# A change to a kernel

A Trainium2 kernel in Tile. Each change is traced through the code before it is run; then its result is given, and at the end why.

## The inputs

From the reference program:

~~~python
kernel_name = 'mk_decoder_postln_d1_seqx_r2_1d0daa'
~~~

The reference program's inputs, by name, type and shape:

~~~text
x: float32 [8, 224, 512]
ctx_768: float32 [8, 750, 384]
L0_attn_norm_w: float32 [512]
L0_attn_Wq: float32 [512, 1024]
L0_attn_Wkv: float32 [512, 2048]
L0_attn_Wo: float32 [1024, 512]
L0_attn_q_gamma: float32 [16, 64]
L0_attn_k_gamma: float32 [16, 64]
L0_xattn_Wq: float32 [512, 1024]
L0_xattn_Wk: float32 [384, 1024]
L0_xattn_Wv: float32 [384, 1024]
L0_xattn_Wo: float32 [1024, 512]
L0_xattn_bo: float32 [512]
L0_ffn_w_gate: float32 [2048, 512]
L0_ffn_w_up: float32 [2048, 512]
L0_ffn_w_down: float32 [512, 2048]
~~~

## The kernel

This version passes the check below. Parts that the changes do not touch are left out, as marked.

~~~python
from contextlib import ExitStack
from functools import partial
import concourse.bass as bass
import concourse.tile as tile
from concourse import mybir
from concourse._compat import with_exitstack
from concourse.masks import make_identity
F32 = mybir.dt.float32
BF16 = mybir.dt.bfloat16
AF = mybir.ActivationFunctionType
ALU = mybir.AluOpType
AX = mybir.AxisListType
# ... lines 13 to 19 left out
B, S, DIM = 8, 224, 512
SC, CD = 750, 384
HEADS, DH = 16, 64
INNER = HEADS * DH
HID = 2048
P = 128
Q32 = 32
KEYS = ((0, P), (P, S - P))
NT = len(KEYS)
NX = B * S // P
KD = DIM // P
KC = CD // P
NPAIR = HEADS // 2
CT = 125
NCT = SC // CT
HALF = SC // 2
NSUM = 5
QH = 4
NCHUNK = 4
CHUNK = DIM * HID // P // NCHUNK
PIECE = 1024
# ... lines 41 to 47 left out
def decoder_block(ctx: ExitStack, tc: tile.TileContext, a: dict, out: bass.AP):
# ... lines 49 to 64 left out
    ws = [wpool.tile([P, KD, INNER], F32, tag="w", name=n) for n in ("wq", "wk", "wv")]
# ... lines 66 to 69 left out
    norm_w = const.tile([P, KD, 1], F32, name="norm_w")
# ... lines 71 to 83 left out
    for i in range(4, NX // 2):
# ... lines 85 to 87 left out
    for i in range(NX // 2, NX):
        load_x(i)
    dram = ctx.enter_context(tc.tile_pool(name="dram", bufs=1, space=bass.MemoryType.DRAM))
    room = wpool.tile([P, KD * INNER], F32, tag="w", name="w_room")
# ... lines 92 to 119 left out
    room_steps = room_sums(0), room_sums(1)
# ... lines 121 to 129 left out
    def rsqrt(y, v):
        nc.gpsimd.tensor_tensor(
            y, v, mhalf.to_broadcast([P, v.shape[-1]]), ALU.pow
        )
    def statistics(y, mv, ve):
# ... lines 135 to 137 left out
        nc.vector.tensor_scalar(ve, mv[:, 1:2], LN_EPS, None, ALU.add)
    def layernorm(tiles):
        n = len(tiles)
        mv = stat.tile([P, n, 2], F32, tag=f"ln_mv{n}", name="ln_mv")
        ve = stat.tile([P, n, 1], F32, tag=f"ln_ve{n}", name="ln_ve")
        rs = stat.tile([P, n, 1], F32, tag=f"ln_rs{n}", name="ln_rs")
        for j, i in enumerate(tiles):
            statistics(x[i], mv[:, j, :], ve[:, j, :])
        rsqrt(rs[:, :, 0], ve[:, :, 0])
        def scale():
            for j, i in enumerate(tiles):
                nc.vector.tensor_scalar(
                    x[i], x[i], mv[:, j, 0:1], rs[:, j, :], ALU.subtract, ALU.mult
                )
        return scale
# ... lines 153 to 159 left out
    needs = [
        range(-(-S * b // P), -(-S * (b + 1) // P)) for b in range(B)
    ]
    completes = [range(S * b // P, S * (b + 1) // P) for b in range(B)]
# ... lines 164 to 171 left out
    def project_out(ps, oT, w, i, name, pairs=(0, NPAIR), mm=None):
        if pairs[0] == 0:
            mm = ps.tile([P, DIM], F32, tag="mm", name=name)
        c = i * P % (2 * S)
        n = min(P, 2 * S - c)
        for k in range(*pairs):
            for at, row, m in ((c, 0, n), (0, n, P - n)):
                if m:
                    nc.tensor.matmul(
                        mm[row : row + m, :],
                        lhsT=oT[:, k, at : at + m],
# ... lines 183 to 187 left out
    def half_products(product, a, b, sums_a, sums_b, dest, parts, acc, third=None, fill=None):
        def filling(n):
            for _ in range(n if fill else 0):
                fill.pop(0)()
        between = bool(fill)
        (a11, a12), (_, a22) = a
        (b11, _), (b21, b22) = b
# ... lines 195 to 220 left out
        if between:
            nc.gpsimd.tensor_tensor(c22, c22, u4, ALU.add)
            nc.scalar.copy(c11, z_)
            nc.gpsimd.tensor_tensor(c11, c11, m1, ALU.add)
        else:
            nc.gpsimd.tensor_tensor(c11, c11, m1, ALU.add)
            nc.gpsimd.tensor_tensor(c22, c22, u4, ALU.add)
# ... lines 228 to 231 left out
        nc.vector.tensor_tensor(c21, w_, u2, ALU.add)
# ... lines 233 to 237 left out
    G = 2 * S
    NG = B // 2
    NS = NG * NPAIR
    NB = S // Q32
    TAIL = G % P
    first = [-(-G * g // P) for g in range(NG + 1)]
    closed = [range(G * g // P, G * (g + 1) // P) for g in range(NG)]
    opened = [range(first[g], first[g + 1]) for g in range(NG)]
    with tc.tile_pool(name="a_sb", bufs=2) as sb, tc.tile_pool(
        name="a_mm", bufs=3, space=PSUM
    ) as ps_mm, tc.tile_pool(name="a_sc", bufs=2, space=PSUM) as ps_sc, tc.tile_pool(
        name="a_ov", bufs=1, space=PSUM
    ) as ps_ov, tc.manual_schedule(engines=ENGINES):
        xnT = sb.tile([P, KD, 2 * G], F32, name="xnT", bufs=1)
        rms = stat.tile([P, NX], F32, name="rms", bufs=1)
        rms_rs = stat.tile([P, NX], F32, name="rms_rs", bufs=1)
        sums_x = sb.tile([P, 4, KD // 2, S], F32, name="x_sums", bufs=1)
        work = room.rearrange("p (s i k n) -> p s i k n", s=4, i=4, n=P)
        sums_qk = dram.tile([P, NPAIR, 4, KD // 2, P], F32, name="qk_sums")
        trs, mms = {}, {}
        xn, qk, sq_qk, inv, v, oT, rcs = {}, {}, {}, {}, {}, {}, {}
# ... lines 259 to 261 left out
        def square(i):
            sq = sb.tile([P, DIM], BF16, name="sq_x", bufs=1)
            nc.scalar.activation(sq, x[i], AF.Square, accum_out=rms[:, i : i + 1])
        def rms_norms(i0, i1):
            r = rms[:, i0:i1]
            nc.vector.tensor_scalar(r, r, 1.0 / DIM, RMS_EPS, ALU.mult, ALU.add)
            rsqrt(rms_rs[:, i0:i1], r)
        def scale_x(i, eng=None):
            xn[i] = sb.tile([P, DIM], F32, name="xn")
            rs = rms_rs[:, i : i + 1]
            if eng is None:
                nc.scalar.activation(xn[i], x[i], AF.Identity, scale=rs)
            else:
                eng.tensor_scalar(xn[i], x[i], rs, None, ALU.mult)
        def transpose_xn(i):
            y = xn.pop(i)
            trs[i] = tr = ps_mm.tile([P, KD, P], F32, tag="mm", name="tr_x")
            for k in range(KD):
                nc.tensor.transpose(tr[:, k, :], y[:, k * P : (k + 1) * P], ident)
        def copy_xn(i):
            c = i * P % (2 * G)
            nc.vector.tensor_tensor(
                xnT[:, :, c : c + P], trs.pop(i), norm_w.to_broadcast([P, KD, P]),
                ALU.mult,
# ... lines 286 to 289 left out
        def block_qk(m, w, cols):
# ... lines 291 to 298 left out
            for k in range(KD):
                nc.tensor.matmul(
# ... lines 301 to 304 left out
                    stop=(k == KD - 1),
# ... lines 306 to 309 left out
        def sum_weights(hp, i):
            q, k = ([w[:, 2 * kh : 2 * kh + 2, hp * P : (hp + 1) * P] for kh in range(2)]
                for w in (wq, wk))
            t = [work[:, hp % 4, j] for j in range(4)]
            y, p, r = (
                (t[0], k[0], q[0]), (t[1], k[1], t[0]), (t[2], k[1], k[0]), (t[3], q[1], t[1]),
            )[i]
            nc.gpsimd.tensor_tensor(y, p, r, ALU.subtract)
            if i == 3:
                nc.sync.dma_start(out=sums_qk[:, hp], in_=work[:, hp % 4])
# ... lines 320 to 325 left out
        def sum_input(g, i):
            (a11, a12), (a21, a22) = input_blocks(g)
            t = [sums_x[:, j] for j in range(4)]
            y, p, q, op = (
                (t[0], a21, a22, ALU.add),
# ... lines 331 to 375 left out
        def head_norms(m):
            quarter = sb.tile([P, 4 * NB], F32, name="nm_q", bufs=1)
            nc.vector.tensor_reduce(
                quarter, sq_qk[m].rearrange("p w (b c) -> p (w b) c", c=Q32), AX.X, ALU.add,
                apply_transpose=True,
            )
            other = sb.tile([P, 4 * NB], F32, name="nm_o", bufs=1)
            for q in range(P // Q32):
                o = q ^ 1
                nc.vector.tensor_copy(
                    other[q * Q32 : (q + 1) * Q32], quarter[o * Q32 : (o + 1) * Q32]
                )
            nc.vector.tensor_tensor(quarter, quarter, other, ALU.add)
            nc.vector.tensor_scalar(quarter, quarter, 1e-24, None, ALU.max)
            inv[m] = sb.tile([P, 2, 2 * NB, 1], F32, name="nm_i")
            rsqrt(inv[m].rearrange("p w b o -> p (w b o)"), quarter)
        def scale_qk(m):
            rb, r = sq_qk.pop(m), inv.pop(m)
            for w in range(2):
                nc.vector.transpose(rb[:, w], r[:, w].to_broadcast([P, 2 * NB, Q32]))
            for w in range(2):
                nc.vector.scalar_tensor_tensor(
                    qk[m][:, w], qk[m][:, w], gscale[:, w, m % NPAIR, :], rb[:, w],
                    ALU.mult, ALU.mult,
                )
        def project_v(i, c):
            mm = ps_mm.tile([P, 512], F32, tag="mm", name="mm_v")
            at = i * P % (2 * G)
            for k in range(KD):
                nc.tensor.matmul(
# ... lines 406 to 409 left out
                    stop=(k == KD - 1),
# ... lines 411 to 415 left out
        def self_scores(m):
            qT, kT = qk[m][:, 0], qk[m][:, 1]
            scs = []
            for u in range(2):
                sc = ps_sc.tile([P, 2, 512], F32, tag="sc", name="sc_a")
                sc = sc[:, :, 0 : NT * S].rearrange("p j (t q) -> p j t q", t=NT)
                scs.append(sc)
                for kt, (k0, n) in enumerate(KEYS):
                    for j in range(2):
                        h0, c = j * DH, u * S
                        nc.tensor.matmul(
                            sc[:n, j, kt, :],
                            lhsT=kT[h0 : h0 + DH, c + k0 : c + k0 + n],
                            rhs=qT[h0 : h0 + DH, c : c + S],
# ... lines 430 to 433 left out
            for u in range(2):
                pr, sc = prs[u], scs[u]
                for y, f, by in ((sc, AF.Tanh, 1.0 / SOFTCLAMP), (pr, AF.Exp, SOFTCLAMP * SCALE)):
                    for kt, (_, n) in enumerate(KEYS):
                        calls.append(partial(
# ... lines 439 to 441 left out
        def inverse_sums(m):
            quarter = sb.tile([P, 2, 2, NB, NT, P // Q32], F32, name="sm_q", bufs=1)
            for u in range(2):
                nc.vector.tensor_reduce(
                    quarter[:, u, :, :, :, 0].rearrange("p j b t -> p j t b"),
                    prs[u].rearrange("p j t (b c) -> p j t b c", c=Q32),
                    AX.X, ALU.add, apply_transpose=True,
                )
                yield
            flat = quarter.rearrange("p u j b t g -> p (u j b t) g")
            for g in range(1, P // Q32):
                nc.vector.tensor_copy(
                    flat[:Q32, :, g], flat[g * Q32 : (g + 1) * Q32, :, 0]
                )
            tot = sb.tile([Q32, 2, 2, NB], F32, name="sm_t", bufs=1)
            nc.vector.tensor_reduce(
                tot.rearrange("p u j b -> p (u j b)"),
                quarter[:Q32].rearrange("p u j b t g -> p (u j b) (t g)"), AX.X, ALU.add,
            )
            isum = sb.tile([P, 2, 2 * NB, 1], F32, name="sm_i", bufs=1)
            for j in range(2):
                nc.vector.reciprocal(
                    isum[:Q32, j, :, 0].rearrange("p (u b) -> p u b", u=2), tot[:, :, j]
                )
            for g in range(1, P // Q32):
                nc.vector.tensor_copy(
                    isum[g * Q32 : (g + 1) * Q32, g // 2, :, 0],
                    isum[:Q32, g // 2, :, 0],
                )
            rcs[m] = sb.tile([P, 2, S], F32, name="rc_a", bufs=1)
            for j in range(2):
                half = slice(j * DH, (j + 1) * DH)
                nc.vector.transpose(
                    rcs[m][half].rearrange("p u q -> p (u q)"),
                    isum[half, j].to_broadcast([DH, 2 * NB, Q32]),
                )
            yield
        def self_values(m):
            g, hp = divmod(m, NPAIR)
            ov = ps_ov.tile([P, 2, 256], F32, name="ov_a")
            for u in range(2):
                vt, pr = v[2 * g + u, hp // 4], prs[u]
                for kt, (_, n) in enumerate(KEYS):
                    for j in range(2):
                        h0, c = j * DH, (2 * hp + j) % 8 * DH
                        nc.tensor.matmul(
                            ov[h0 : h0 + DH, u, :S],
                            lhsT=vt[:n, kt, c : c + DH],
# ... lines 490 to 493 left out
            ovs[m] = ov
        def weigh(m):
            g, hp = divmod(m, NPAIR)
            ov = ovs.pop(m)
            oT[m] = sb.tile([P, 2, S], F32, name="oT", bufs=14)
            nc.vector.tensor_tensor(oT[m], ov[:, :, :S], rcs.pop(m), ALU.mult)
            if g % 2 == 0:
                if hp == 0:
                    tails[g] = sb.tile([P, NPAIR, TAIL], F32, name="oT_tail", bufs=1)
                nc.gpsimd.tensor_copy(tails[g][:, hp, :], oT[m][:, 1, S - TAIL :])
        def self_output(g, i, hp0=0, hp1=NPAIR):
            if hp0 == 0:
                outs[i] = ps_mm.tile([P, DIM], F32, tag="mm", name="mm_o")
            mm = outs[i]
            at = i * P - g * G
            for hp in range(hp0, hp1):
                o = oT[g * NPAIR + hp].rearrange("p u q -> p (u q)")
# ... lines 511 to 524 left out
            nc.vector.tensor_tensor(x[i], mm, x[i], ALU.add)
            due.append(i)
        ctx_even = xw = None
        CTX = KC * SC + 4 * HALF
        contexts = {}
        def open_context(b, t):
            contexts[b] = (
                t[:, : KC * SC].rearrange("p (k r s) -> p k r s", k=KC, r=2),
                t[:, KC * SC :].rearrange("p (i s) -> p i s", i=4),
            )
        def load_context(b):
            nc.sync.dma_start(
                out=contexts[b][0].rearrange("p k r s -> p k (r s)"),
                in_=a["ctxT"][b].rearrange("(k p) s -> p k s", p=P),
            )
        def sum_context(b, i):
            c, s = contexts[b]
            y, p, q, op = (
                (s[:, 0], c[:, 0, 1], c[:, 1, 1], ALU.add),
                (s[:, 1], s[:, 0], c[:, 0, 0], ALU.subtract),
                (s[:, 2], c[:, 0, 0], c[:, 0, 1], ALU.subtract),
                (s[:, 3], c[:, 1, 0], s[:, 1], ALU.subtract),
            )[i]
            nc.gpsimd.tensor_tensor(y, p, q, op)
        def load_blocks(j, g):
            src = a[("xattn_Wk", "xattn_Wv")[j]].rearrange("(k p) n -> p k n", p=P)
            c = 2 * g * P
            nc.sync.dma_start(out=xw[:, j, 0:KC], in_=src[:, :, c : c + P])
            nc.sync.dma_start(
                out=xw[:, j, KC : KC + 2], in_=src[:, 1:KC, c + P : c + 2 * P]
            )
            nc.sync.dma_start(out=xw[:, j, KC + 2 :], in_=sums_w[:, j, g])
        tails, outs, due, scales, ovs = {}, {}, [], [], {}
# ... lines 558 to 560 left out
        for _ in range(20):
# ... lines 562 to 582 left out
        nc.vector.tensor_scalar(gscale, gam, 1.0, DH**0.5, ALU.add, ALU.mult)
        head_norms(0)
        for i in range(4):
# ... lines 586 to 588 left out
            sum_weights(2, i)
# ... lines 590 to 597 left out
        for m in range(NS):
            g, hp = divmod(m, NPAIR)
            ahead = opened[g + 1] if g + 1 < NG else ()
            if m > 0:
                self_values(m - 1)
            calls = self_scores(m)
            if m > 0:
                weigh(m - 1)
# ... lines 606 to 616 stand in the diff
                f()
            sums = inverse_sums(m)
            next(sums)
            if m + 1 < NS:
# ... lines 621 to 626 stand in the diff
            turned = ahead[hp - 2] if 2 <= hp < 2 + len(ahead) else None
            if turned is not None:
                transpose_xn(turned)
            if hp == 5 and ahead:
                if turned is not None:
                    copy_xn(turned)
                for i in range(4):
                    sum_input(g + 1, i)
# ... lines 635 to 640 left out
            if turned is not None and hp < 5:
# ... lines 642 to 644 left out
            scales.clear()
            for _ in sums:
                pass
# ... lines 648 to 654 left out
            if m == NPAIR - 1:
                stream = wpool.tile([P, 2, 7, KD // 2, P], F32, tag="w", name="w_slot")
                load_slot(m + 3)
                wo = load_w("attn_Wo", INNER // P, DIM)
# ... lines 659 to 663 left out
            if m == NS - 3:
                xw = wpool.tile([P, 2, KC + 2 + NSUM, P], F32, tag="w", name="xw")
                xwq = wpool.tile([P, KD, INNER], F32, tag="w", name="xattn_Wq")
                ctx_even = wpool.tile([P, CTX], F32, tag="w", name="ctx_even")
                open_context(0, ctx_even)
                load_context(0)
                load_blocks(0, 0)
# ... lines 671 to 673 left out
                load_blocks(1, 0)
            if m == NS - 1:
                for i in range(4):
                    sum_context(0, i)
        last = closed[NG - 1]
        for i in last[:2]:
            self_output(NG - 1, i, 0, NPAIR - 1)
        self_values(NS - 1)
        weigh(NS - 1)
        for i in last[:2]:
# ... lines 684 to 691 stand in the diff
    ternary = [dram.tile([P, NCHUNK, CHUNK], BF16, name=f"tern{i}") for i in range(3)]
    wdeq = const.tile([P, 3], F32, name="wdeq")
    rounder = const.tile([P, 1], F32, name="rounder")
    nc.vector.memset(rounder, ROUND)
    unrounder = const.tile([P, 1], F32, name="unrounder")
    nc.vector.memset(unrounder, -ROUND)
    ln_mv = const.tile([P, NX, 2], F32, name="ln_mvs")
    ln_ve = const.tile([P, NX, 1], F32, name="ln_ves")
    ln_rs = const.tile([P, NX, 1], F32, name="ln_rss")
    x_mx = const.tile([P, NX, 1], F32, name="x_mx")
    x_qs = const.tile([P, NX, 1], F32, name="x_qs")
    x_deq = const.tile([P, NX, 2], F32, name="x_deq")
    quant = ctx.enter_context(tc.tile_pool(name="quant", bufs=1, reuse_waits="tile"))
    xqTs = {}
    def roots(i0, i1):
        rsqrt(ln_rs[:, i0:i1, 0], ln_ve[:, i0:i1, 0])
    def normalise_x(i):
        nc.vector.tensor_scalar(
            x[i], x[i], ln_mv[:, i, 0:1], ln_rs[:, i, :], ALU.subtract, ALU.mult
        )
        nc.vector.tensor_reduce(
            x_mx[:, i, :], x[i], AX.X, ALU.max, apply_absolute_value=True
        )
    def row_scale(qs, mx):
        nc.vector.tensor_scalar(mx, mx, CLIP, None, ALU.max)
        nc.vector.reciprocal(qs, mx)
        nc.vector.tensor_scalar(qs, qs, 127.0, None, ALU.mult)
    def row_scales(i0, i1):
        mx = x_mx[:, i0:i1, 0]
        row_scale(x_qs[:, i0:i1, 0], mx)
        for j in range(2):
# ... lines 723 to 732 stand in the diff
    with tc.tile_pool(name="c_sb", bufs=2, reuse_waits="tile") as sb, tc.tile_pool(
        name="c_mm", bufs=7, space=PSUM, reuse_waits="tile"
    ) as ps_mm, tc.tile_pool(
        name="c_ov", bufs=1, space=PSUM, reuse_waits="tile"
    ) as ps_ov, tc.manual_schedule(engines=ENGINES):
        ctx_odd = sb.tile([P, CTX], F32, name="ctx_odd", bufs=1)
        for b in range(1, B):
            open_context(b, (ctx_even, ctx_odd)[b % 2])
        xwo = load_w("xattn_Wo", INNER // P, DIM)
        load_context(1)
        bo = sb.tile([P, DIM], F32, name="bo", bufs=1)
        nc.sync.dma_start(out=bo, in_=a["xattn_bo"].partition_broadcast(P))
        stage = sb.tile([P, 2, CHUNK], F32, name="w_stage", bufs=1)
# ... lines 746 to 752 stand in the diff
            name = ("w_gateT", "w_upT", "w_downT")[i]
            kk = (HID // P if i == 2 else KD) // NCHUNK
            nc.sync.dma_start(
                out=stage[:, s, :].rearrange("p (k n) -> p k n", k=kk),
                in_=a[name].rearrange("(k p) n -> p k n", p=P)[:, c * kk : (c + 1) * kk, :],
            )
        def weight_sum(i, c, s):
            nc.scalar.activation(
                stage[:, s, :], stage[:, s, :], AF.Abs, accum_out=parts[:, i, c : c + 1]
            )
        def weight_means():
            tot = ps_mm.tile([P, 3, NCHUNK], F32, tag="mm", name="w_tot")
            nc.tensor.matmul(
                tot.rearrange("p i c -> p (i c)"),
# ... lines 767 to 771 left out
            nc.vector.tensor_reduce(wmean, tot, AX.X, ALU.add)
            nc.vector.tensor_scalar(
                wmean, wmean, 1.0 / (DIM * HID), CLIP, ALU.mult, ALU.max
            )
            nc.vector.reciprocal(wscale, wmean)
            nc.vector.tensor_scalar(wdeq, wmean, 1.0 / 127.0, None, ALU.mult)
        def weight_round(i, c, s, h):
            piece = stage[:, s, h * PIECE : (h + 1) * PIECE]
# ... lines 780 to 785 left out
        def weight_store(i, c, s, h):
            piece = stage[:, s, h * PIECE : (h + 1) * PIECE]
            w = sb.tile([P, PIECE], BF16, name="w_t", bufs=1)
            nc.scalar.activation(w, piece, AF.Identity, bias=unrounder)
            nc.sync.dma_start(
                out=ternary[i][:, c, h * PIECE : (h + 1) * PIECE], in_=w
            )
        def load_ternary(i, k, n):
            w = wpool.tile([P, k, n], BF16, tag="w", name=f"ternary{i}")
            nc.sync.dma_start(
                out=w.rearrange("p k n -> p (k n)"),
                in_=ternary[i].rearrange("p c n -> p (c n)"),
            )
            return w
        def weight_steps():
            chunks = [(i, c) for i in range(3) for c in range(NCHUNK)]
            stage_chunk(*chunks[0], 0)
            for n, (i, c) in enumerate(chunks):
# ... lines 804 to 806 left out
                acts.append(partial(weight_sum, i, c, n % 2))
# ... lines 808 to 811 left out
            for n, (i, c) in enumerate(chunks):
                for h in range(CHUNK // PIECE):
# ... lines 814 to 819 left out
                    acts.append(lambda at=before: late.append(weight_round(*at)))
            yield
            weight_store(*before)
        def transpose_x(b):
            for i in needs[b]:
                tr = ps_mm.tile([P, KD, P], F32, tag="mm", name="tr_x1")
                for k in range(KD):
                    nc.tensor.transpose(
                        tr[:, k, :], x[i][:, k * P : (k + 1) * P], ident
                    )
                for pb, c, at, n in pieces(i):
                    if pb not in xT:
                        xT[pb] = sb.tile([P, KD, S], F32, name="xT")
                    nc.scalar.copy(xT[pb][:, :, c : c + n], tr[:, :, at : at + n])
        VN = QH * DH
        def products_kv(b, j, product, dest):
            c, sums = contexts[b]
            b11, b21, b31, b22, b32, t1, t2, t3, t4n, dif = (
                xw[:, j, i] for i in range(KC + 2 + NSUM)
            )
            like = lambda t: shaped(t, j)
            part = lambda name: like(sb.tile([P, HALF + 9], F32, name=name, bufs=1))
            return half_products(
                product,
                [[c[:, k, r] for k in range(2)] for r in range(2)],
                ((b11, None), (b21, b22)),
                [sums[:, i] for i in range(4)],
                (t1, t2, t3, t4n),
                dest,
                [part(n) for n in ("cm1", "cu2", "cu4")],
                [
                    like(ps_mm.tile([P, 512], F32, tag="mm", name=f"{'kv'[j]}_{n}"))
                    for n in ("x", "z", "w")
                ],
                (c[:, 2, 0], c[:, 2, 1], b31, b32, dif),
            )
        def shaped(t, j):
            if j == 0:
                return t[:, :HALF]
            return t[:CT, : NCT // 2 * P].rearrange("p (t n) -> p t n", n=P)
        def key_product(mm, c, w, start):
# ... lines 861 to 863 left out
        def value_product(mm, c, w, start):
            for t in range(NCT // 2):
                nc.tensor.matmul(
                    mm[:, t, :], lhsT=c[:, t * CT : (t + 1) * CT], rhs=w,
                    start=start and t == 0, stop=True, skip_group_check=True,
                )
        def queries(xT, hp):
            qT = sb.tile([P, S], F32, name="cqT")
            mm = ps_mm.tile([P, S], F32, tag="mm", name="mm_q")
            for k in range(KD):
                nc.tensor.matmul(
                    mm,
                    lhsT=xwq[:, k, hp * P : (hp + 1) * P],
                    rhs=xT[:, k, :],
                    start=(k == 0),
                    stop=(k == KD - 1),
# ... lines 880 to 888 stand in the diff
                    for j in range(2)
                ]
                for i in range(2):
                    ct = 2 * c2 + i
                    for j in range(2):
                        h0 = j * DH
                        nc.tensor.matmul(
                            sc[j][:, i, :],
                            lhsT=kT[h0 : h0 + DH, ct * CT : (ct + 1) * CT],
                            rhs=qT[h0 : h0 + DH, :],
                            start=True,
                            stop=True,
                        )
                for j in range(2):
                    nc.scalar.copy(pT[:, j, 2 * c2 : 2 * c2 + 2, :], sc[j])
                    if c2 > 0:
                        nc.vector.tensor_tensor(
                            m2[:, j], sc[j], pT[:, j, 0:2, :] if c2 == 1 else m2[:, j],
                            ALU.max,
                        )
# ... lines 909 to 940 stand in the diff
                    lo, hi = 1, 3
                elif last:
                    lo, hi = (0, 1) if g == 1 else (3, 4)
                own = slice(lo, hi)
                nc.vector.tensor_copy(
# ... lines 946 to 960 stand in the diff
                    pT[:, j],
                    nm[:CT, j]
                    .rearrange("p (o q) -> p o q", o=1)
# ... lines 964 to 996 stand in the diff
            )
        def cross_add(i):
            nc.gpsimd.tensor_tensor(x[i], x[i], bo, ALU.add)
            nc.vector.tensor_tensor(x[i], outs.pop(i), x[i], ALU.add)
            statistics(x[i], ln_mv[:, i, :], ln_ve[:, i, :])
# ... lines 1002 to 1099 stand in the diff
    ) as ps_mm, tc.tile_pool(
        name="f_dn", bufs=2, space=PSUM, reuse_waits="tile"
    ) as ps_dn, tc.manual_schedule(engines=ENGINES):
        hs, mhs, hqs, dns, deqs = {}, {}, {}, {}, {}
        NC = HID // 512
        END = NX - 1
        def gate_up(i, c):
            if c == 0:
                hs[i] = sb.tile([P, HID], F32, name="h")
                mhs[i] = stat.tile([P, NC], F32, name="mh_c")
            cols = slice(c * 512, (c + 1) * 512)
            acc = []
            for w in (wg, wu):
                mm = ps_mm.tile([P, 512], F32, tag="mm", name="mm_f")
                for k in range(KD):
                    nc.tensor.matmul(
# ... lines 1116 to 1119 left out
                        stop=(k == KD - 1),
                    )
                acc.append(mm)
            gate = sb.tile([P, 512], F32, name="gate", bufs=3)
            nc.scalar.activation(gate, acc[0], AF.Silu, scale=x_deq[:, i, 0:1])
            nc.vector.scalar_tensor_tensor(
                hs[i][:, cols], acc[1], x_deq[:, i, 1:2], gate, ALU.mult, ALU.mult
            )
            if i == END:
                nc.vector.tensor_reduce(
                    mhs[i][:, c : c + 1], hs[i][:, cols], AX.X, ALU.max,
                    apply_absolute_value=True,
                )
        def scale_h(i):
            mh = stat.tile([P, 1], F32, name="mh")
            nc.vector.tensor_reduce(
                mh, mhs[i] if i == END else hs[i], AX.X, ALU.max,
# ... lines 1137 to 1141 left out
            nc.vector.tensor_scalar(deq, wdeq[:, 2:3], mh, None, ALU.mult)
            deqs[i] = qs, deq
        HALF_H = HID // 2
        def round_h(i):
            h, (qs, _) = hs[i], deqs[i]
            q = hqs[i] = sb.tile([P, HID], BF16, name="hq_q")
            for part in (slice(0, HALF_H), slice(HALF_H, HID)):
# ... lines 1149 to 1157 left out
        def quantise_h(i):
            h, q = hs.pop(i), hqs[i]
# ... lines 1160 to 1162 left out
            hqT = sb.tile([P, HID // P, P], BF16, name="hqT", bufs=4)
            nc.sync.dma_start_transpose(out=hqT, in_=q)
            hqs[i] = hqT
        def quantise_end():
            h, (qs, _) = hs[END], deqs[END]
            q = hqs[END] = sb.tile([P, HID], BF16, name="hq_q")
# ... lines 1169 to 1171 left out
            nc.vector.tensor_scalar(
                h[:, :HALF_H], h[:, :HALF_H], qs, ROUND, ALU.mult, ALU.add
            )
            for part in (slice(0, HALF_H), slice(HALF_H, HID)):
# ... lines 1176 to 1178 left out
        def transpose_end():
            q = hqs[END]
            hqs[END] = hqT = sb.tile([P, HID // P, P], BF16, name="hqT", bufs=4)
# ... lines 1182 to 1187 left out
        def contract(i, parts=1):
            hqT = hqs.pop(i)
            n = DIM // parts
            dns[i] = [
# ... lines 1192 to 1194 left out
                for _ in range(parts)
            ]
            for c, dn in enumerate(dns[i]):
                for k in range(HID // P):
                    nc.tensor.matmul(
                        dn,
                        lhsT=hqT[:, k, :],
                        rhs=wd[:, k, c * n : (c + 1) * n],
                        start=(k == 0),
                        stop=(k == HID // P - 1),
                    )
        groups = ((0, 6), (6, 9), (9, 12), (12, END), (END, NX))
        ready = []
        def add(i):
            _, deq = deqs.pop(i)
            nc.vector.scalar_tensor_tensor(
                x[i], dns.pop(i)[0], deq, x[i], ALU.mult, ALU.add
            )
            statistics(x[i], ln_mv[:, i, :], ln_ve[:, i, :])
            for i0, i1 in groups:
                if i == i1 - 1:
                    roots(i0, i1)
                    ready.extend(range(i0, i1))
        def store(eng, n):
            for i in ready[:n]:
                eng.tensor_scalar(
                    x[i], x[i], ln_mv[:, i, 0:1], ln_rs[:, i, :], ALU.subtract, ALU.mult
# ... lines 1222 to 1224 left out
        def finish_end():
            _, deq = deqs.pop(END)
            halves = [x[END][:, c : c + DIM // 2] for c in range(0, DIM, DIM // 2)]
            st = stat.tile([P, 2, 6], F32, name="ln_st2", bufs=1)
            for c, (y, dn) in enumerate(zip(halves, dns.pop(END))):
                nc.vector.scalar_tensor_tensor(y, dn, deq, y, ALU.mult, ALU.add)
# ... lines 1231 to 1233 left out
            nc.vector.tensor_scalar(ln_ve[:, END, :], mv[:, 1:2], LN_EPS, None, ALU.add)
            rsqrt(rs, ln_ve[:, END, :])
            store(nc.vector, 1)
            for c, y in enumerate(halves):
                nc.vector.tensor_scalar(
                    y, y, mv[:, 0:1], rs, ALU.subtract, ALU.mult
                )
                nc.sync.dma_start(
                    out=x_out[END * P :, c * DIM // 2 : (c + 1) * DIM // 2], in_=y
                )
        LAG = 3
        for i in range(NX):
# ... lines 1246 to 1252 stand in the diff
                    round_h(i - 1)
                    quantise_h(i - 1)
                    store(nc.gpsimd, 3 if i > 10 else 2)
            scale_h(i)
            if i - LAG >= 0:
                contract(i - LAG)
            if i == 1:
                roots(NX - 3, NX)
            if i == 2:
                for t in range(NX - 3, NX):
                    normalise_x(t)
                row_scales(NX - 3, NX)
        quantise_end()
        contract(NX - 3)
        add(NX - 4)
        transpose_end()
        contract(NX - 2)
        add(NX - 3)
        store(nc.vector, 3)
        contract(END, 2)
        add(NX - 2)
# ... lines 1274 to 1278 left out
):
# ... lines 1280 to 1308 left out
    out = nc.dram_tensor("out", (B, S, DIM), F32, kind="ExternalOutput").ap()
# ... lines 1310 to 1313 left out
~~~

## The check

Each version is built for the chip and then run in the instruction-level simulator with its race detector on. The run must end, and the outputs must be finite and agree with the reference within bounds. A version can fail by a data race, a semaphore race, a deadlock, NaN or inf, wrong values, a read of memory that it has not written, or a refusal by the build. The simulator fills memory that was never written with NaN and refuses most reads of bytes that still belong to an earlier tile. Tile gives a tile its slot at its first write; tiles of one tag take their slots in the order in which the code first writes them, while other ready work may be reordered; a deadlock over slots is found when the kernel is built.

## Change 1, to the kernel above

~~~diff
--- before.py
+++ after.py
@@ -606,11 +606,6 @@
             for i in due:
                 scales.append(layernorm([i]))
             due.clear()
-            if m < NPAIR - 1:
-                for i in range(4):
-                    sum_weights((m + 3) % NPAIR, i)
-            for _ in range({10: 1, 11: 1, 12: 1, 13: 2, 15: 1, 16: 1, 17: 1, 18: 2}.get(m, 0)):
-                next(room_steps[m // 15])
             products = products_qk(m + 2, calls) if m + 2 < NS else iter(())
             next(products, None)
             for f in calls:
@@ -621,6 +616,11 @@
                 scale_qk(m + 1)
             for _ in products:
                 pass
+            if m < NPAIR - 1:
+                for i in range(4):
+                    sum_weights((m + 3) % NPAIR, i)
+            for _ in range({10: 1, 11: 1, 12: 1, 13: 2, 15: 1, 16: 1, 17: 1, 18: 2}.get(m, 0)):
+                next(room_steps[m // 15])
             next(sums)
             if m + 2 < NS:
                 square_qk(m + 2)
@@ -684,8 +684,8 @@
             self_output(NG - 1, i, NPAIR - 1)
         for i in last[2:]:
             self_output(NG - 1, i)
-        for i in due:
-            layernorm([i])()
+        for f in [layernorm([i]) for i in due]:
+            f()
     wmean = const.tile([P, 3], F32, name="wmean")
     wscale = const.tile([P, 3], F32, name="wscale")
     parts = const.tile([P, 3, NCHUNK], F32, name="w_parts")
@@ -723,10 +723,8 @@
             nc.vector.tensor_scalar(
                 x_deq[:, i0:i1, j], mx, wdeq[:, j : j + 1], None, ALU.mult
             )
-    def quantise_x(i):
-        r = quant.tile([P, DIM], F32, name="xq_r")
+    def quantise_x(i, r, q):
         nc.scalar.activation(r, x[i], AF.Identity, bias=rounder, scale=x_qs[:, i, :])
-        q = quant.tile([P, DIM], BF16, name="xq_q")
         nc.scalar.activation(q, r, AF.Identity, bias=unrounder)
         xqTs[i] = quant.tile([P, KD, P], BF16, name="xqT", bufs=3)
         nc.sync.dma_start_transpose(out=xqTs[i], in_=q)
@@ -746,7 +744,7 @@
         oT = sb.tile([P, NPAIR, 2 * S], F32, name="coT", bufs=1)
         mx = sb.tile([P, 2, S], F32, name="cmx", bufs=1)
         nc.vector.memset(mx, -3.0e38)
-        csm = sb.tile([P, 2, S], F32, name="csm", bufs=1)
+        csm = sb.tile([P, 2, 2, S], F32, name="csm", bufs=1)
         nc.vector.memset(csm, 0.0)
         xT = {}
         def stage_chunk(i, c, s):
@@ -880,9 +878,9 @@
                 )
             nc.scalar.activation(qT, mm, AF.Identity, scale=SCALE)
             return qT
-        def scores(kT, qT):
+        def scores(kT, qT, quarter):
             pT = sb.tile([CT, 2, NCT, S], F32, name="cpT")
-            m2 = sb.tile([CT, 2, 2, S], F32, name="cm2", bufs=1)
+            m2 = sb.tile([P, 2, 2, S], F32, tag="cm2", name="cm2", bufs=1)[:CT]
             for c2 in range(NCT // 2):
                 sc = [
                     ps_mm.tile([CT, 2, S], F32, tag="mm", name=f"sc_c{j}")
@@ -909,32 +907,41 @@
             nc.vector.tensor_tensor(
                 mx[:CT], m2[:, :, 0, :], m2[:, :, 1, :], ALU.max
             )
+            nc.vector.tensor_reduce(
+                quarter, mx.rearrange("p j (b c) -> p (j b) c", c=Q32), AX.X, ALU.max,
+                apply_transpose=True,
+            )
             return pT
-        def across(first, last):
-            kinds = slice(1 if last else 0, 1 if first else 2)
-            quarter = sb.tile([P, 2, 2 * NB], F32, name="mx_r", bufs=1)
-            for k, y, op in ((0, mx, ALU.max), (1, csm, ALU.add))[kinds]:
+        def across(quarter, first, last):
+            kinds = slice(2 if last else 0, 2 if first else 4)
+            if not first:
                 nc.vector.tensor_reduce(
-                    quarter[:, k], y.rearrange("p j (b c) -> p (j b) c", c=Q32), AX.X, op,
+                    quarter[:, 2:].rearrange("p u n -> p (u n)"),
+                    csm.rearrange("p u j (b c) -> p (u j b) c", c=Q32), AX.X, ALU.add,
                     apply_transpose=True,
                 )
-            side = sb.tile([Q32, 2, 2 * NB, P // Q32], F32, name="mx_s", bufs=1)
+            side = sb.tile([Q32, 4, 2 * NB, P // Q32], F32, name="mx_s", bufs=1)
             for g in range(P // Q32):
                 nc.vector.tensor_copy(
                     side[:, kinds, :, g], quarter[g * Q32 : (g + 1) * Q32, kinds]
                 )
-            res = sb.tile([P, 4, NB, 1], F32, name="mx_n")
+            res = sb.tile([P, 4, 2 * NB, 1], F32, name="mx_n", bufs=1)
             if not last:
                 nc.vector.tensor_reduce(
-                    res[:Q32, 1:3, :, 0].rearrange("p j b -> p (j b)"), side[:, 0], AX.X,
-                    ALU.max, negate=True,
+                    res[:Q32, 1:3, :, 0].rearrange("p u n -> p (u n)"),
+                    side[:, 0:2].rearrange("p u n g -> p (u n) g"), AX.X, ALU.max,
+                    negate=True,
                 )
             if not first:
-                tot = sb.tile([Q32, 2, NB], F32, name="mx_t", bufs=1)
+                tot = sb.tile([Q32, 2, 2, NB], F32, name="mx_t", bufs=1)
                 nc.vector.tensor_reduce(
-                    tot.rearrange("p j b -> p (j b)"), side[:, 1], AX.X, ALU.add
-                )
-                nc.vector.reciprocal(res[:Q32, 0:4:3, :, 0], tot)
+                    tot.rearrange("p u j b -> p (u j b)"),
+                    side[:, 2:4].rearrange("p u n g -> p (u n) g"), AX.X, ALU.add,
+                )
+                for j in range(2):
+                    nc.vector.reciprocal(
+                        res[:Q32, 3 * j, :, 0].rearrange("p (u b) -> p u b", u=2), tot[:, :, j]
+                    )
             for g in range(1, P // Q32):
                 lo, hi = (0, 3) if g == 1 else (1, 4)
                 if first:
@@ -946,15 +953,14 @@
                     res[g * Q32 : (g + 1) * Q32, own, :, 0], res[:Q32, own, :, 0]
                 )
             return res
-        def negated_maxima(res):
+        def negated_maxima(res, u):
             nm = ps_mm.tile([P, 2, S], F32, tag="mm", name="mx_b")
             nc.vector.transpose(
                 nm.rearrange("p j q -> p (j q)"),
-                res[:, 1:3].rearrange("p j b o -> p (j b) o").to_broadcast([P, 2 * NB, Q32]),
+                res[:, 1 + u].to_broadcast([P, 2 * NB, Q32]),
             )
             return nm
-        def exponentials(pT, nm):
-            psum = csm[:CT]
+        def less_maxima(pT, nm):
             for j in range(2):
                 nc.vector.tensor_tensor(
                     pT[:, j],
@@ -964,33 +970,41 @@
                     .to_broadcast([CT, NCT, S]),
                     ALU.add,
                 )
+        def exponentials(pT, u):
+            psum = csm[:CT, u]
+            for j in range(2):
                 nc.scalar.activation(pT[:, j], pT[:, j], AF.Exp)
                 half = sb.tile([CT, NCT // 2, S], F32, name="csh", bufs=1)
                 nc.gpsimd.tensor_tensor(half, pT[:, j, 0:3], pT[:, j, 3:6], ALU.add)
                 nc.gpsimd.tensor_tensor(psum[:, j], half[:, 0], half[:, 1], ALU.add)
                 nc.gpsimd.tensor_tensor(psum[:, j], psum[:, j], half[:, 2], ALU.add)
-        def weighted(hp, pT, v):
-            ov = ps_ov.tile([P, S], F32, name="ov_c")
-            for ct in range(NCT):
-                for j in range(2):
-                    h0, hq = j * DH, (2 * hp + j) % QH
-                    nc.tensor.matmul(
-                        ov[h0 : h0 + DH, :],
-                        lhsT=v[:, ct, hq * DH : (hq + 1) * DH],
-                        rhs=pT[:, j, ct, :],
-                        start=(ct == 0),
-                        stop=(ct == NCT - 1),
-                    )
+        def weighted(d, pTs, v):
+            ov = ps_ov.tile([P, 2, 256], F32, name="ov_c")
+            for u in range(2):
+                for ct in range(NCT):
+                    for j in range(2):
+                        h0, hq = j * DH, 2 * u + j
+                        nc.tensor.matmul(
+                            ov[h0 : h0 + DH, u, :S],
+                            lhsT=v[:, ct, hq * DH : (hq + 1) * DH],
+                            rhs=pTs[u][:, j, ct, :],
+                            start=(ct == 0),
+                            stop=(ct == NCT - 1),
+                        )
             return ov
-        def normalise(b, hp, ov, res):
-            rc = sb.tile([P, S], F32, name="rc_c", bufs=1)
+        def normalise(d, ov, res):
+            b, hp = units[2 * d]
+            rc = sb.tile([P, 2, 2, S], F32, tag="cm2", name="rc_c", bufs=1)[:, 0]
             for j in range(2):
                 half = slice(j * DH, (j + 1) * DH)
                 nc.vector.transpose(
-                    rc[half], res[half, 3 * j].to_broadcast([DH, NB, Q32])
+                    rc[half].rearrange("p u q -> p (u q)"),
+                    res[half, 3 * j].to_broadcast([DH, 2 * NB, Q32]),
                 )
             c = b % 2 * S
-            nc.vector.tensor_tensor(oT[:, hp, c : c + S], ov, rc, ALU.mult)
+            nc.vector.tensor_tensor(
+                oT[:, hp : hp + 2, c : c + S], ov[:, :, :S], rc, ALU.mult
+            )
         def cross_project(i, k0, k1):
             outs[i] = project_out(
                 ps_mm, oT, xwo, i, "mm_co", (k0, k1), outs.get(i)
@@ -1002,98 +1016,128 @@
         def cross_finish(i):
             cross_project(i, 0, NPAIR)
             cross_add(i)
+        def quantise_first(i):
+            quantise_x(
+                i,
+                sb.tile([P, 2, 2, S], F32, tag="cm2", name="xq_r", bufs=1)
+                .rearrange("p i j q -> p (i j q)")[:, :DIM],
+                sb.tile([P, PIECE], BF16, tag="w_t", name="xq_q", bufs=1)[:, :DIM],
+            )
         norm_at = {}
         for n, i0, i1 in ((4 * NPAIR + 2, 0, 7), (7 * NPAIR + 1, 7, NX - 3)):
             norm_at[n] = (roots, i0, i1)
             for i in range(i0, i1):
                 norm_at[n + 1 + i - i0] = (normalise_x, i)
             norm_at[n + 1 + i1 - i0] = (row_scales, i0, i1)
-        norm_at[6 * NPAIR] = (quantise_x, 0)
-        norm_at[6 * NPAIR + 1] = (quantise_x, 1)
+        norm_at[6 * NPAIR] = (quantise_first, 0)
+        norm_at[6 * NPAIR + 2] = (quantise_first, 1)
         units = [(b, hp) for b in range(B) for hp in range(NPAIR)]
+        ND = len(units) // 2
         steps = weight_steps()
-        kq, vs, outs = {}, {}, {}
+        outs = {}
         late, acts, spare = [], [], []
-        def turn_products(n):
-            if n % 2:
-                d = (n + 1) // 2
-                if d >= len(units) // 2:
-                    return iter(())
-                kT = sb.tile([P, 2, SC], F32, name="ckT", bufs=1)
-                for i in range(2):
-                    kq[n + 1 + i] = kT[:, i]
-                return products_kv(
-                    units[n + 1][0], 0, key_product,
-                    lambda r, c: kT[:, c, r * HALF : (r + 1) * HALF],
-                )
-            v = vs[n // 2] = sb.tile([CT, NCT, VN], F32, name="cv", bufs=1)
-            return products_kv(
-                units[n][0], 1, value_product,
+        VN = QH * DH
+        def turn_keys(d):
+            kT = sb.tile([P, 2, SC], F32, name="ckT", bufs=1)
+            return kT, products_kv(
+                units[2 * d][0], 0, key_product,
+                lambda r, c: kT[:, c, r * HALF : (r + 1) * HALF],
+            )
+        def turn_values(d):
+            v = sb.tile([CT, NCT, VN], F32, name="cv", bufs=1)
+            return v, products_kv(
+                units[2 * d][0], 1, value_product,
                 lambda r, c: v[
                     :, r * NCT // 2 : (r + 1) * NCT // 2, c * P : (c + 1) * P
                 ],
             )
-        VN = QH * DH
-        END_U = len(units) - 1
-        qTs = {}
-        transpose_x(0)
-        for n in range(-1, len(units)):
-            if n >= 0:
-                b, hp = units[n]
-                pT = scores(kq.pop(n), qTs.pop(n))
-                res = across(n == 0, False)
-                nm = negated_maxima(res)
-                norm = norm_at.get(n)
-                if hp != NPAIR - 2 and (norm is None or norm[0] is not roots):
-                    next(steps, None)
-            if n >= 1:
-                ov = weighted(units[n - 1][1], got, vs[(n - 1) // 2])
-            products = turn_products(n)
-            next(products, None)
+        def turn_queries(d, u):
+            b, hp = units[2 * d + u]
+            return queries(xT[b], hp)
+        def weight_step():
+            next(steps, None)
             for f in acts:
                 f()
             acts.clear()
-            if n < END_U:
-                nb, nhp = units[n + 1]
-                qTs[n + 1] = queries(xT[nb], nhp)
-            if n >= 0:
-                exponentials(pT, nm)
-                got = pT
-                if hp == NPAIR - 2 and b + 1 < B:
-                    transpose_x(b + 1)
-            for _ in products:
+        transpose_x(0)
+        kT, keys = turn_keys(0)
+        for _ in keys:
+            pass
+        load_blocks(0, 1)
+        qTs = [turn_queries(0, u) for u in range(2)]
+        for d in range(ND):
+            b, hp = units[2 * d]
+            more = d + 1 < ND
+            if d > 0:
+                ov = weighted(d - 1, pTs, v)
+            quarter = sb.tile([P, 4, 2 * NB], F32, name="mx_r", bufs=1)
+            pTs = [scores(kT[:, u], qTs[u], quarter[:, u]) for u in range(2)]
+            res = across(quarter, d == 0, False)
+            qTs = []
+            if more:
+                qTs.append(turn_queries(d + 1, 0))
+            v, values = turn_values(d)
+            next(values)
+            nm = negated_maxima(res, 0)
+            if more:
+                qTs.append(turn_queries(d + 1, 1))
+            less_maxima(pTs[0], nm)
+            exponentials(pTs[0], 0)
+            for _ in values:
                 pass
-            if n >= 1:
-                normalise(*units[n - 1], ov, res)
-            if n < END_U - 1:
-                d = (n + 1) // 2 + 1
-                if d < len(units) // 2:
-                    load_blocks((n + 1) % 2, d % (NPAIR // 2))
-            if n >= 0:
-                if hp == NPAIR - 2 and b + 2 < B:
-                    load_context(b + 2)
-                if 2 <= hp < 6 and b + 1 < B:
-                    sum_context(b + 1, hp - 2)
+            if more:
+                load_blocks(1, (d + 1) % (NPAIR // 2))
+            if d > 0:
+                normalise(d - 1, ov, res)
             for f in late:
                 f()
             late.clear()
-            if n >= 0 and norm is not None:
-                norm[0](*norm[1:])
-            if n >= 1 and units[n - 1][1] == NPAIR - 1:
-                spare.extend(i for i in completes[units[n - 1][0]] if i != NX - 3)
+            if more:
+                kT, keys = turn_keys(d + 1)
+                next(keys)
+            nm = negated_maxima(res, 1)
+            less_maxima(pTs[1], nm)
+            exponentials(pTs[1], 1)
+            if more:
+                for _ in keys:
+                    pass
+                if d + 2 < ND:
+                    load_blocks(0, (d + 2) % (NPAIR // 2))
+            if hp == NPAIR - 4 and b + 1 < B:
+                transpose_x(b + 1)
+            if hp == NPAIR - 2 and b + 2 < B:
+                load_context(b + 2)
+            if hp in (2, 4) and b + 1 < B:
+                for i in range(2):
+                    sum_context(b + 1, hp - 2 + i)
+            weight_step()
+            for n in (2 * d, 2 * d + 1):
+                if n in norm_at:
+                    norm_at[n][0](*norm_at[n][1:])
+            if d > 0 and units[2 * d - 1][1] == NPAIR - 1:
+                spare.extend(i for i in completes[units[2 * d - 1][0]] if i != NX - 3)
             if spare:
                 cross_finish(spare.pop(0))
-            if n == END_U - 1:
-                wg = load_ternary(0, KD, HID)
-                wu = load_ternary(1, KD, HID)
-                wd = load_ternary(2, HID // P, DIM)
+                for f in late:
+                    f()
+                late.clear()
+                weight_step()
+        for _ in steps:
+            for f in acts + late:
+                f()
+            acts.clear()
+            late.clear()
+        wg = load_ternary(0, KD, HID)
+        wu = load_ternary(1, KD, HID)
+        wd = load_ternary(2, HID // P, DIM)
         cross_finish(NX - 3)
-        cross_project(NX - 2, 0, NPAIR - 1)
-        ov = weighted(units[END_U][1], got, vs[END_U // 2])
-        normalise(*units[END_U], ov, across(False, True))
-        cross_project(NX - 1, 0, NPAIR - 1)
+        cross_project(NX - 2, 0, NPAIR - 2)
+        cross_project(NX - 1, 0, NPAIR - 2)
+        ov = weighted(ND - 1, pTs, v)
+        quarter = sb.tile([P, 4, 2 * NB], F32, name="mx_r", bufs=1)
+        normalise(ND - 1, ov, across(quarter, False, True))
         for i in (NX - 2, NX - 1):
-            cross_project(i, NPAIR - 1, NPAIR)
+            cross_project(i, NPAIR - 2, NPAIR)
             cross_add(i)
     with tc.tile_pool(name="f_sb", bufs=2, reuse_waits="tile") as sb, tc.tile_pool(
         name="f_mm", bufs=6, space=PSUM, reuse_waits="tile"
@@ -1246,7 +1290,11 @@
             for c in range(NC):
                 gate_up(i, c)
                 if c == 0 and i + 2 < NX:
-                    quantise_x(i + 2)
+                    quantise_x(
+                        i + 2,
+                        sb.tile([P, DIM], F32, name="xq_r", bufs=1),
+                        sb.tile([P, DIM], BF16, name="xq_q", bufs=1),
+                    )
                 if c == 1 and i - LAG - 1 >= 0:
                     add(i - LAG - 1)
                 if c == 2 and i >= 1:
~~~

### Trace

1. The hunks, in order.
- Self-attention loop: `sum_weights` and the `room_steps` advance move behind `products`.
- Tail of self-attention: every `layernorm([i])` in `due` is built before any scale runs. This touches tags `ln_mv1`, `ln_ve1`, `ln_rs1`.
- `quantise_x` takes `r` and `q` as arguments. Both tiles leave pool `quant`.
- `csm` grows to [P,2,2,S]. `cm2` becomes a tag shared by `m2`, `rc_c` and `xq_r`.
- `scores` now reduces `mx` into `quarter`. `across` handles two units at once, and `res` is [P,4,14,1] with bufs=1.
- `negated_maxima`, `less_maxima`, `exponentials`, `weighted` and `normalise` take a unit or pair index. `ov` is [P,2,256], one bank.
- `quantise_first` uses tags `cm2` and `w_t`. Its keys are 48 and 50.
- The 65-trip loop over `n` becomes a 32-trip loop over `d`, with new places for products, queries, contexts, `norm_at` and `cross_finish`.
- The last phase passes its own `xq_r` and `xq_q`.

2. `sum_weights` and the tail layernorms. The first sums write `work` and then DMA it to `sums_qk`; one of their readers, `load_slot`, is in left-out lines. At the tail, `last` is `closed[3]`, 1344//128=10 to 1792//128=14, so `due` holds four tiles. In this `tc.manual_schedule` region VectorE issues its instructions in the order written, so four `ln_mv1` tiles must be live before the first scale. The bufs of `stat` is left out. The question stays unsettled, and no fault is claimed from it.

3. `quarter` and `res`: is any part read unwritten? At d=0, `scores` writes `quarter[:, 0]` and `quarter[:, 1]`, and `kinds` is 0:2, so only those are copied. From d=1 the `csm` reduction fills `quarter[:, 2:]`, and `kinds` is 0:4. At the end `kinds` is 2:4. In `res`, planes 1:3 reach all four quadrants for the maxima. Plane 0 reaches quadrants 0 and 1, plane 3 reaches 1 to 3 except at the last call, where it reaches 2 and 3. `normalise` reads plane 0 on partitions 0-63 and plane 3 on 64-127. All written.

4. `csm` timing. `exponentials(pTs[u], u)` of pair d writes `csm[:CT, u]` after `across` of pair d has read the sums of d-1. Partitions 125-127 come from `nc.vector.memset(csm, 0.0)`. Sound.

5. `ov` bank. 2×256 fp32 is 2 KiB. The groups j=0 and j=1 lie on different quadrants. The start of u=1 clears written-bits only after the u=0 groups have finished; the PSUM page of the Trainium skill says such a start clears bits over the bank and quadrants, not data. The u=0 sums survive.

6. Slots. `weighted(d - 1, pTs, v)` precedes `scores`, so both `cpT` slots and `cv` lose their last reader before new writes. `kT` for d+1 is written after the scores of d. `m2`, `rc` and `xq_r` each end before the next `cm2` tile is written in code order. `xq_r` needs 512 of 896 floats. `csm` adds 1,792 bytes while the quant tiles free 3,072 bytes in this phase; no space concern.

7. Contexts and xT. At hp=4, queries for hp 6 and 7 are issued before `transpose_x(b + 1)`, which may open `xT[b+2]` in the slot of `xT[b]`. At hp=6 the queries use `xT[b+1]`, by then complete. `load_context(b + 2)` at hp=6 follows the last values of b. The four sums of b+1 run at hp 2 and 4. Weight blocks are reloaded only after the matching product is drained. All in order.

8. Weight steps. In the closing loop, `for f in acts + late` builds its list first, so a lambda that appends to `late` would lose its call at `late.clear()`. Does any step remain there? The printed chunks are 12 plus 24 pieces plus an end, near 38 (some yields are left out). The loop calls `weight_step` 32 times plus once for each of tiles 0-10, 43 in all. The loop probably has nothing left.

9. `norm_at` against `cross_finish`. The table holds n=34: `roots(0, 7)`, which reads `ln_ve[:, 0:7, 0]`. The only printed writer of `ln_ve[:, i]` in this phase is `statistics(x[i], ln_mv[:, i, :], ln_ve[:, i, :])` in `cross_add(i)`. So when is `cross_add(6)` issued? `completes[3]` is range(672//128, 896//128) = 5, 6. Earlier lists are drained: tiles 3 and 4 go at d=12 and 13.
- d=16 (n=32, 33): `units[31]` is (3, 7), so spare becomes [5, 6], and tile 5 is popped.
- d=17 (n=34, 35): the `for n in (2 * d, 2 * d + 1)` loop comes first and issues `roots(0, 7)`. Only afterwards does `if spare:` pop tile 6.

In the removed loop, tile 5 went at n=32, tile 6 at n=33 and the roots at n=34, so the table fitted. Now `pow` on GpSimd reads column 6 of `ln_ve` before any instruction writes it.

10. Can reordering save it? The dependency follows trace order: the write by tile 6 comes after the read, so it is a write after read and waits. Could column 6 hold older data? `ln_ve = const.tile([P, NX, 1], F32, name="ln_ves")` is new, with no memset printed; only columns 0-5 are written. The read is of unwritten bytes on every schedule. `ln_rs[:, 6]` inherits them, and `normalise_x(6)` at n=41 would spread them into `x[6]`.

11. The second group repeats it. n=57 falls in d=28, `roots(7, 11)`. `completes[6]` is 10, 11, with 11 excluded. Tile 10 enters `spare` at d=28 itself, after the roots, so column 10 is also read unwritten.

12. Remaining places. `quantise_first` at n=48 and 50 follows `row_scales(0, 7)` at n=42. The tail projects pairs 0-5 of tiles 12 and 13 after `normalise(30)` wrote hp 4 and 5; pairs 6 and 7 follow the last `normalise`. Each is ordered.

13. Weighing. The certain fault is `roots(0, 7)` at d=17 reading `ln_ve[:, 6]` ahead of its only writer, repeated with column 10 at d=28. The slot question of step 2 is only possible, resting on an unseen bufs. The forecast is a read of memory never written.

Verdict before the run: it reads memory that it has not written, or goes out of bounds (chance of passing: 4 in 100).

### Result

The version read memory that it had not written, or went out of bounds.

~~~text
RuntimeError: Attempt to read data for sbuf tensor ln_ves_4013 (id: 562) accessed memory that's partially uninitialized
~~~

## Trying a fix

Steps 9 to 11 found it: `ln_ves_4013` is the tile behind `ln_ve`, and "partially uninitialized" fits `roots(0, 7)` with only column 6 unwritten. Both keys must fall in the pair after tiles 6 and 10; moving the table's starts also mends step 11's repeat.

~~~diff
--- before.py
+++ after.py
@@ -1025,5 +1025,5 @@
             )
         norm_at = {}
-        for n, i0, i1 in ((4 * NPAIR + 2, 0, 7), (7 * NPAIR + 1, 7, NX - 3)):
+        for n, i0, i1 in ((4 * NPAIR + 4, 0, 7), (7 * NPAIR + 2, 7, NX - 3)):
             norm_at[n] = (roots, i0, i1)
             for i in range(i0, i1):
~~~

The roots now fall at n=36 (d=18) and n=58 (d=29), after tiles 6 and 10 at d=17 and d=28. The first group ends at n=44, before `quantise_first` at 48. The second ends with `row_scales` at n=63, exactly the last key the loop visits. No tile or count grows. What remains is a later fault that this one hid, such as in the left-out yields of `weight_steps`; passing looks likely. Chance of passing: 85 in 100.

The patched version passed the check.

The run confirms that keys 36 and 58 clear the read and that the check finds no second fault behind it; the patched version was not run on a chip. The patch cures the fault and gives up nothing of the change. "Both keys must fall in the pair after" is too strict: keys 38 or 39 would also serve the first group, and the `norm_at` loop could instead stand after `if spare:`.

## Why change 1 failed

The deciding rule, that a read such as this one needs an earlier write of every byte it covers, comes from the check and the message. Before the change, one trip per unit popped tile 6 at n=33 and tile 10 at n=56, before keys 34 and 57. A chip would be harmed (not run): stale bytes would set `ln_rs[:, 6]`, and `normalise_x` would scale `x[6]` by it.

The trace in hindsight. Step 9 decided it, by placing the pop of tile 6 after the roots in the same trip; steps 10 and 11 followed it through, and their counts hold on recount.

Step 3 is false in "plane 3 reaches 1 to 3 except at the last call": g == 1 copies planes 0 to 2 only, so once written plane 3 sits in quadrants 0, 2 and 3 on every such call. Its conclusion stands, since plane 3 is read on partitions 64-127. Step 1 is false in listing `less_maxima` among the functions that take a unit or pair index: it takes only `pT` and `nm`. Nothing later rests on that.

Step 2 rested on left-out bufs and step 8 on left-out yields. The patched version keeps both places unchanged, so its pass settles them for this check.

To carry over. When a loop is regrouped so that one trip covers two old ones, recompute every table keyed by the old index against the new trip in which each producer is issued, including the order of reader and producer inside that trip.
